# A change to a kernel

A Trainium2 kernel in raw Bass. Each change is traced through the code before it is run; then its result is given, and at the end why.

## The inputs

From the reference program:

~~~python
kernel_name = 'mk_recurrent_d1_jaxref_r4_dee1c3'
_drawn_inputs = setup_inputs
def setup_inputs(seed: int=0):
    np.random.seed(seed)
    _w = jnp.asarray
    def _L0_attn_setup():
        import jax, jax.numpy as jnp
        import numpy as np
        B, S, H = (4, 512, 512)
        key = jax.random.key(seed)
        k1, k2, k3 = jax.random.split(key, 3)
        xav_qkv = float(np.sqrt(6.0 / (H + 3 * H)))
        xav_out = float(np.sqrt(6.0 / (H + H)))
        return {'hidden_states': jax.random.normal(k1, (B, S, H), dtype=jnp.float32), 'w_qkv': jax.random.uniform(k2, (3 * H, H), minval=-xav_qkv, maxval=xav_qkv, dtype=jnp.float32), 'b_qkv': jnp.zeros((3 * H,), dtype=jnp.float32), 'w_out': jax.random.uniform(k3, (H, H), minval=-xav_out, maxval=xav_out, dtype=jnp.float32), 'b_out': jnp.zeros((H,), dtype=jnp.float32)}
    _L0_attn_in = _L0_attn_setup()
    def _L0_ffn_setup():
        import jax, jax.numpy as jnp
        import numpy as np
        TOP_K = 2
        EPS = 1e-06
        key = jax.random.key(seed)
        ks = jax.random.split(key, 5)
        B, S, D, E = (4, 512, 512, 8)
        sd = 1.0 / np.sqrt(D)
        return {'x': jax.random.normal(ks[0], (B, S, D), jnp.float32), 'router_w': jax.random.normal(ks[1], (D, E), jnp.float32) * sd, 'router_b': jnp.zeros((E,), jnp.float32), 'expert_w': jax.random.normal(ks[2], (E, D, D), jnp.float32) * sd, 'expert_b': jnp.zeros((E, D), jnp.float32), 'proj_w': jax.random.normal(ks[3], (D, D), jnp.float32) * sd, 'proj_b': jnp.zeros((D,), jnp.float32), 'norm_w': jnp.ones((D,), jnp.float32)}
    _L0_ffn_in = _L0_ffn_setup()
    _d = {'L0_attn_hidden_states': _L0_attn_in['hidden_states'], 'L0_attn_w_qkv': _L0_attn_in['w_qkv'], 'L0_attn_b_qkv': _L0_attn_in['b_qkv'], 'L0_attn_w_out': _L0_attn_in['w_out'], 'L0_attn_b_out': _L0_attn_in['b_out'], 'L0_ffn_router_w': _L0_ffn_in['router_w'], 'L0_ffn_router_b': _L0_ffn_in['router_b'], 'L0_ffn_expert_w': _L0_ffn_in['expert_w'], 'L0_ffn_expert_b': _L0_ffn_in['expert_b'], 'L0_ffn_proj_w': _L0_ffn_in['proj_w'], 'L0_ffn_proj_b': _L0_ffn_in['proj_b'], 'L0_ffn_norm_w': _L0_ffn_in['norm_w']}
    _x0 = _d['L0_attn_hidden_states']
    _d['L0_attn_hidden_states'] = jax.random.normal(jax.random.fold_in(jax.random.key(seed), 1), (2, 1024, 512), dtype=_x0.dtype)
    del _x0
    return _d
def setup_inputs(seed=0):
    import zlib
    import numpy as np
    out = dict(_drawn_inputs(seed))
    spreads = {'L0_attn_b_qkv': (0.0, 0.1),
     'L0_attn_b_out': (0.0, 0.1),
     'L0_ffn_router_b': (0.0, 0.446),
     'L0_ffn_expert_b': (0.0, 0.8),
     'L0_ffn_proj_b': (0.0, 0.387),
     'L0_ffn_norm_w': (1.0, 0.2)}
    factors = {}
    for name, (base, spread) in spreads.items():
        noise = np.random.default_rng([zlib.crc32(name.encode()), seed]).standard_normal(out[name].shape)
        drawn = base * np.exp(spread * noise) if base else spread * noise
        out[name] = jnp.asarray(drawn.astype(out[name].dtype))
    for name, factor in factors.items():
        out[name] = (out[name] * factor).astype(out[name].dtype)
    return out
~~~

## The kernel

This version passes the check below. Parts that the changes do not touch are left out, as marked.

~~~python
from contextlib import ExitStack
import concourse.bass as bass
from concourse import mybir
P = 128
F32 = mybir.dt.float32
F32R = mybir.dt.float32r
I32 = mybir.dt.int32
ALU = mybir.AluOpType
ACT = mybir.ActivationFunctionType
AX = mybir.AxisListType
ds = bass.ds
LN_EPS = 1e-5
RMS_EPS = 1e-6
RSQRT_SEED = float(0x5F3759DF)
class Chain:
    def __init__(self, eng, sem):
        self.eng, self.sem, self.base, self.k, self.total = eng, sem, 0, 0, 0
# ... lines 18 to 21 left out
    def enter(self, turn, steps):
        self.total = self.base + self.k
        self.base, self.k, self.steps = self.total + turn * steps, 0, steps
    def leave(self, turns):
        assert self.k == self.steps, (self.k, self.steps)
        self.base, self.k = self.total + turns * self.steps, 0
def gated_attention_moe(nc, x, w_qkv, b_qkv, w_out_t, b_out, router_w, router_b,
                        expert_w, expert_b, proj_w, proj_b, norm_w, out):
    B, S, D = x.shape
    E = router_w.shape[1]
    T = B * S
    KC = D // P
    G = T // P
    GB = S // P
    QB = 4
    NB = GB // QB
    NP = E + 2
    SLOT_TILES = 2 * T // P + E
    R, RY = 4, 8
    SPLITS = (0, 1, 2, E - 1, 3, 4, 5, 6, E)
    EARLY = 4
    SCALE = float(D) ** -0.5
    assert D == KC * P == 512 and GB % QB == 0 and SLOT_TILES % 2 == 0
    x_v = x.rearrange("b (t p) h -> b p t h", p=P)
    x_g = x.rearrange("b (t p) h -> (b t) p h", p=P)
    out_g = out.rearrange("b (t p) h -> (b t) p h", p=P)
    wqkv_v = w_qkv.rearrange("(w c p) h -> w p c h", w=3, p=P)
    wout_v = w_out_t.rearrange("(c p) n -> p c n", p=P)
# ... lines 50 to 52 left out
    s_d = nc.dram_tensor("s_scratch", (T, D), F32).ap()
# ... lines 54 to 56 left out
    s_g = s_d.rearrange("(g p) h -> g p h", p=P)
    y_g = y_d.rearrange("(g p) h -> g p h", p=P)
    with ExitStack() as ctx:
        def sb(name, shape, dt=F32, stack=ctx):
            return stack.enter_context(nc.sbuf_tensor(name, shape, dt))
        def sem(name):
            return ctx.enter_context(nc.semaphore(name))
        def sems(name, n):
            return [sem(f"{name}{i}") for i in range(n)]
        ident = sb("ident", [P, P])
        ones = sb("ones", [P, P])
# ... lines 68 to 73 left out
        bcols = sb("bcols", [P, 3, KC])
        tb = sb("tb", [P, KC])
        stats = sb("stats", [P, GB, 6])
# ... lines 77 to 80 left out
        rw = sb("rw", [P, KC, NP])
        rw_hl = sb("rw_hl", [P, KC, 2, NP], F32R)
        rb_bc = sb("rb_bc", [P, NP])
        sbias = sb("sbias", [P, D])
# ... lines 85 to 97 left out
        xb = sb("xb", [P, GB, D])
        wraw = xb[:, :, :].rearrange("p (a c) n -> p a c n", a=2)
        xn = sb("xn", [P, 2, D])
        with ExitStack() as a:
# ... lines 102 to 114 left out
            prob = sb("prob", [P, S], F32, a)
            so = sb("so", [P, 2, D], F32, a)
        with ExitStack() as a:
            raw = [sb(f"raw_{n}", [P, KC, D], F32, a) for n in ("q", "k", "v", "o")]
        with ExitStack() as a:
            sb("raw_qk", [P, 2, KC, D], F32, a)
            xb1 = sb("xb1", [P, GB, D], F32, a)
        xbs = (xb, xb1)
        assert B == 2 and GB == 2 * KC
        with ExitStack() as a:
            W = sb("W", [P, E, 2, KC, D], F32R, a)
            bias_e = sb("bias_e", [P, E, D], F32, a)
# ... lines 127 to 130 left out
        with ExitStack() as a:
            xf = sb("xf", [P, G - R, D], F32, a)
            sf = sb("sf", [P, G - R, D], F32, a)
            yy = sb("yy", [P, G, D], F32, a)
            y1 = sb("y1", [P, RY, D], F32, a)
            y2 = sb("y2", [P, RY, D], F32, a)
            comb = sb("comb", [P, R, D], F32, a)
# ... lines 138 to 143 left out
        x_at = lambda g: xb[:, g, :] if g < R else xf[:, g - R, :]
        s_at = lambda g: xb[:, R + g, :] if g < R else sf[:, g - R, :]
        rows = (xn[:, 0, :], xn[:, 1, :], xg[:, 0, :], xg[:, 1, :])
# ... lines 147 to 152 stand in the diff
            starts = sb("starts", [P, 2, 2 * E], F32, a)
            slots = sb("slots", [P, SLOT_TILES, E], F32, a)
# ... lines 155 to 162 stand in the diff
        fold = sem("fold")
        fold_h = sem("fold_h")
# ... lines 165 to 170 stand in the diff
        xn_st = sems("xn_st", 2)
        t_done = sem("t_done")
# ... lines 173 to 182 left out
        ab_read = sem("ab_read")
        s_done = sem("s_done")
# ... lines 185 to 189 left out
        so_st = sems("so_st", 2)
# ... lines 191 to 197 left out
        we_in = sems("we_in", 2)
        wr_in = sems("wr_in", 2)
# ... lines 200 to 203 left out
        be_in = sem("be_in")
        ix_in = sem("ix_in")
        xg_in = sems("xg_in", 4)
# ... lines 207 to 210 left out
        y_st = sems("y_st", 2)
        fin_x = sems("fin_x", G // R)
        fin_s = sems("fin_s", G // R)
# ... lines 214 to 216 left out
        y_in = sems("y_in", RY)
        y1_done = sem("y1_done")
        c_done = sem("c_done")
# ... lines 220 to 223 left out
        sq_d = sem("sq_d")
        z_done = sem("z_done")
# ... lines 226 to 238 stand in the diff
            return (we_in[k % 2], 16 * (k // 2 + 1)) if k < BY_POOL else (wr_in[k % 2], 16 * ((k - BY_POOL) // 2 + 1))
        def load_raw(eng, k):
            e = SPLITS[k]
            eng.dma_start(wraw[:, k % 2, :, :], expert_v[e] if e < E else proj_v).then_inc(raw_in(k)[0], 16)
        def halves(m):
            k, c = EARLY + m // 2, slice(m % 2 * KC // 2, (m % 2 + 1) * KC // 2)
# ... lines 245 to 247 left out
        def rsqrt(eng, link, r, v, t):
            link(eng.tensor_scalar(r.bitcast(I32), v.bitcast(I32), -0.5, RSQRT_SEED, ALU.mult, ALU.add))
            for _ in range(3):
                link(eng.tensor_tensor(t, r, r, ALU.mult))
                link(eng.tensor_tensor(t, t, v, ALU.mult))
                link(eng.tensor_scalar(t, t, -0.5, 1.5, ALU.mult, ALU.add))
                link(eng.tensor_tensor(r, r, t, ALU.mult))
        @block.sync
# ... lines 256 to 268 stand in the diff
                    .then_inc(x_in[h], 16)
            for b in range(B):
                with sp.Fori(0, GB // 2) as i:
                    for h in range(2):
# ... lines 273 to 283 stand in the diff
                    .then_inc(y_st[h], 16)
            for i in range(PEEL):
# ... lines 286 to 298 stand in the diff
                .then_inc(vec2_in, 16)
            for n in range(1, G // R):
                w, at = slice(R * n, R * n + R), slice(R * n - R, R * n)
                if n > 1:
                    sp.wait_ge(c_done, R * (n - 1))
                sp.dma_start(xf[:, at, :], x_all[:, w, :]).then_inc(fin_x[n], 16)
# ... lines 305 to 311 stand in the diff
                sp.wait_ge(xn_st[q], 8 * G)
                sp.wait_ge(y_st[q], 8 * SLOT_TILES)
        @block.gpsimd
        def _(pool):
            link = Chain(pool, pl)
            pool.memset(ones[:, :], 1.0).then_inc(const, 1)
            link(pool.memset(ident[:, :], 0.0))
            pool.affine_select(out=ident[:, :], in_=ident[:, :], compare_op=ALU.not_equal, fill=1.0,
                               base=0, pattern=[[-1, P]], channel_multiplier=1).then_inc(const, 1)
            pool.wait_ge(const, 1)
            pool.affine_select(out=tri[:, :], in_=ones[:, :], compare_op=ALU.is_gt, fill=0.0,
                               base=0, pattern=[[1, P]], channel_multiplier=-1).then_inc(const, 1)
            pool.iota(rank8[:, :, :], [[0, G], [-1, E]], base=E, channel_multiplier=0,
                      allow_small_or_imprecise_dtypes=True).then_inc(const, 1)
            pool.iota(thr[:, :, :], [[0, E], [P, G]], base=0, channel_multiplier=0,
                      allow_small_or_imprecise_dtypes=True).then_inc(const, 1)
            pool.iota(slot_i[:, :, :], [[1, SLOT_TILES], [0, E]], base=0, channel_multiplier=0,
                      allow_small_or_imprecise_dtypes=True).then_inc(const, 1)
# ... lines 330 to 342 stand in the diff
            pool.wait_ge(routed, 1)
            pool.wait_ge(zero_out, 16)
# ... lines 345 to 348 left out
            def early_low(k):
                e = SPLITS[k]
                pool.wait_ge(e_hi, k + 1)
                pool.tensor_tensor(W[:, e, 1, :, :], wraw[:, k % 2, :, :], W[:, e, 0, :, :], ALU.subtract)\
# ... lines 353 to 362 stand in the diff
                pool.indirect_dma_start(rows[q], None, xn_d,
                                        bass.IndirectOffsetOnAxis(idx[:, q:q + 1], 0)).then_inc(xg_in[q], 16)
            for q in range(2):
                pool.wait_ge(xn_st[q], 8 * G)
# ... lines 367 to 376 stand in the diff
            with pool.Fori(0, SLOT_TILES // 4 - 1) as i:
                link.enter(i, 4)
# ... lines 379 to 381 left out
            link.leave(SLOT_TILES // 4 - 1)
            for q in range(2):
                pool.wait_ge(y_st[q], 8 * SLOT_TILES)
            def gather_y(g, q):
                for n, y in enumerate((y1, y2)):
                    pool.indirect_dma_start(y[:, q, :], None, y_d,
# ... lines 388 to 418 stand in the diff
                nc.scalar.copy(dst, sc[:, (n % 4) // 2, n % 2, :]).then_inc(fold_h, 1)
            for n in range(KC):
                fold_high(n)
            for b in range(B):
                def hi(g, t, h):
                    act.wait_ge(t_done, g + 1)
                    nc.scalar.copy(st_h[:, h, :, :], tp[:, h, :, :]).then_inc(hi_done, 1)
                    act.wait_ge(hi_done, g + 1)
                    nc.scalar.copy(xt_h[:, :, ds(t * P, P)], st_h[:, h, :, :]).then_inc(xh_done, 1)
                def v_hi(g, t, h):
                    act.wait_ge(ab_full, 24 * b + t + 1)
                    nc.scalar.copy(v_h[:, ds(t, 1), :].rearrange("p a n -> p (a n)"), ab[:, h, :]).then_inc(ab_hi, 1)
# ... lines 431 to 433 left out
                with act.Fori(0, GB // 2 - 1) as i:
                    for h in range(2):
                        v_hi(g0 + 2 * i + h, 2 * i + h, h)
# ... lines 437 to 448 stand in the diff
                    act.wait_ge(*raw_in(k))
                    nc.scalar.copy(W[:, e, 0, :, :], wraw[:, k % 2, :, :]).then_inc(e_hi, 1)
                def attention_block(i, route_here=False, tail=False):
                    for c in range(KC):
                        act.wait_ge(ab_full, 24 * b + 8 + 8 * i + c + 1)
                        nc.scalar.activation(t_h[:, c, :], ab[:, c % 2, :], ACT.Identity, bias=tb[:, c:c + 1])\
                            .then_inc(ab_hi, 1)
                    def pt_split(j):
                        act.wait_ge(ptr_done, 1 + g0 + QB * i + j + 1)
                        nc.scalar.copy(pt_h[:, j % 2, :, :], tp[:, :, :, :].rearrange("p a c n -> p (a c) n"))\
                            .then_inc(pt_hi, 1)
                    for j in range(QB):
# ... lines 461 to 464 left out
                        act.wait_ge(mx, g0 + QB * i + j + 1)
                        act.wait_ge(ptr_done, g0 + QB * i + j + 1)
# ... lines 467 to 480 left out
            def g_split(i, h):
                act.wait_ge(g_t, i + 1)
                nc.scalar.copy(st_h[:, h, :, :], tp[:, h, :, :]).then_inc(g_hi, 1)
            def silu(i, h):
                act.wait_ge(ab_read, 2 + 24 * B + i + 1)
                nc.scalar.activation(yt[:, h, :], yt[:, h, :], ACT.Silu).then_inc(silu_d, 1)
            def w_high(m):
                k, whole, high, _ = halves(m)
                act.wait_ge(*raw_in(k))
                nc.scalar.copy(high, whole).then_inc(w_hi, 1)
            def load_next(k):
                act.wait_ge(w_lo, 2 * (k - 1 - EARLY))
                load_raw(act, k)
            act.wait_ge(s_done, G)
# ... lines 495 to 498 left out
            act.wait_ge(ab_full, 24 * B)
# ... lines 500 to 518 left out
            def normalise(g):
                act.wait_ge(fin_x[g // R], 16)
                nc.scalar.activation(yy[:, g, :], x_at(g), ACT.Identity, bias=shift[:, g:g + 1],
                                     scale=rstd[:, g:g + 1]).then_inc(xn_back, 1)
            def c_split(g):
                act.wait_ge(c_t, g + 1)
                nc.scalar.copy(st_h[:, g % 2, :, :], tp[:, g % 2, :, :]).then_inc(c_hi, 1)
            def squares(g):
                act.wait_ge(ab_read, 2 + 24 * B + SLOT_TILES + g + 1)
# ... lines 528 to 534 stand in the diff
            act.wait_ge(vec2_in, 32)
            nc.scalar.copy(pb_h[:, :], pb[:, :]).then_inc(pb_hi, 1)
# ... lines 537 to 541 left out
        def _(dve):
            link = Chain(dve, dv)
# ... lines 544 to 562 stand in the diff
                ve, vo = stats[:, :, 2], stats[:, :, 5]
                m, r = mean[:, g0:g0 + GB], rstd[:, g0:g0 + GB]
# ... lines 565 to 567 left out
                link(vec.tensor_tensor(v, ve, vo, ALU.add))
                link(vec.tensor_scalar(a, a, 0.25, LN_EPS, ALU.mult, ALU.add))
                link(vec.scalar_tensor_tensor(v, v, 1.0 / D, a, ALU.mult, ALU.add))
                link(vec.tensor_tensor(m, me, mo, ALU.add))
# ... lines 572 to 574 left out
            def normalise(b, t, h, first=False):
                g = GB * b + t
                if not first:
                    dve.wait_ge(t_done, g - 1)
                    dve.wait_ge(xn_st[h], 8 * (g - h))
                vec.tensor_scalar(xn[:, h, :], xbs[b][:, ds(t, 1), :].rearrange("p a n -> p (a n)"),
                                  mean[:, ds(g, 1)], rstd[:, ds(g, 1)], ALU.subtract, ALU.mult).then_inc(xn_ready, 1)
            def lo(b, t, h):
# ... lines 583 to 586 left out
                vec.tensor_copy(xt_l[:, :, ds(t * P, P)], st_l[:, h, :, :]).then_inc(xl_done, 1)
            def read_logits(b):
# ... lines 589 to 591 left out
                link(vec.tensor_reduce(L, two.rearrange("p (t a n) -> p t n a", t=GB, a=2), AX.X, ALU.add))
                link(vec.tensor_tensor(L, L, rb_bc[:, :].unsqueeze(1).to_broadcast([P, GB, NP]), ALU.add))
                dve.sem_inc(lg_read, 1)
            def v_lo(b, t, h):
                dve.wait_ge(ab_hi, 16 * b + t + 1)
                vec.tensor_tensor(v_l[:, ds(t, 1), :].rearrange("p a n -> p (a n)"), ab[:, h, :],
                                  v_h[:, ds(t, 1), :].rearrange("p a n -> p (a n)"), ALU.subtract).then_inc(ab_read, 1)
            def fold_low(n):
                dve.wait_ge(fold_h, n + 1)
# ... lines 601 to 615 stand in the diff
                wide = lambda n: route[:, n, :, :]
                per_token = lambda v: v.unsqueeze(2).to_broadcast([P, G, E])
                def best(values, top, last, onehot):
# ... lines 619 to 621 left out
                    link(vec.tensor_reduce(last, wide(0), AX.X, ALU.max))
                    link(vec.tensor_tensor(onehot, rank8[:, :, :], per_token(last), ALU.is_equal))
                best(L, row(0), row(1), wide(1))
                link(vec.scalar_tensor_tensor(wide(2), wide(1), -3e38, L, ALU.mult, ALU.add))
                best(wide(2), row(2), row(1), wide(3))
                vec.tensor_tensor(wide(4), wide(1), wide(3), ALU.add).then_inc(a_done, 1)
# ... lines 628 to 652 left out
                n_tiles, first = small[:, 8, 0:E], small[:, 11, 0:E]
# ... lines 654 to 670 left out
                link(vec.tensor_tensor(wide(7), wide(7), wide(5), ALU.add))
                for onehot, pos in ((wide(1), pos1), (wide(3), pos2)):
                    link(vec.tensor_tensor(wide(8), wide(7), onehot, ALU.mult))
                    link(vec.tensor_reduce(row(1), wide(8), AX.X, ALU.add))
                    link(vec.tensor_copy(pos[:, :], row(1)))
                    at, cell = row(2).bitcast(I32), (cell1 if pos is pos1 else cell2)
                    link(vec.tensor_scalar(at, pos[:, :], P - 1, None, ALU.bitwise_and))
                    link(vec.tensor_scalar(cell[:, :], pos[:, :], P.bit_length() - 1, None, ALU.logical_shift_right))
                    link(vec.scalar_tensor_tensor(cell[:, :], at, float(SLOT_TILES), cell[:, :], ALU.mult, ALU.add))
# ... lines 680 to 685 left out
            batch_stats(0)
            normalise(0, 0, 0, True)
# ... lines 688 to 694 stand in the diff
                with dve.Fori(0, GB // 2 - 1) as i:
                    for h in range(2):
# ... lines 697 to 702 left out
                    v_lo(b, GB - 2 + h, h)
                if b + 1 < B:
# ... lines 705 to 710 stand in the diff
                    normalise(b + 1, 1, 1)
                    fold_low(KC + 3)
                    read_logits(b)
                def attention_block(i, routing=None, tail=False):
# ... lines 715 to 717 left out
                    for c in range(KC):
                        dve.wait_ge(ab_hi, 16 * b + 8 + KC * i + c + 1)
                        vec.scalar_tensor_tensor(t_l[:, c, :], ab[:, c % 2, :], tb[:, c:c + 1], t_h[:, c, :],
                                                 ALU.add, ALU.subtract).then_inc(ab_read, 1)
# ... lines 722 to 724 left out
                    def row_max(j):
                        n = g0 + QB * i + j
                        key = logits[:, ds(n, 1), E:E + 1].rearrange("p a n -> p (a n)")
                        dve.wait_ge(s_done, n + 1)
# ... lines 729 to 732 left out
                    def pt_low(j):
                        dve.wait_ge(pt_hi, g0 + QB * i + j + 1)
                        vec.tensor_tensor(pt_l[:, j % 2, :, :], tp[:, :, :, :].rearrange("p a c n -> p (a c) n"),
                                          pt_h[:, j % 2, :, :], ALU.subtract).then_inc(pt_lo, 1)
                    def attn_out(j):
                        dve.wait_ge(ab_full, 24 * b + 8 + 8 * i + 4 + j + 1)
                        link(vec.reciprocal(small[:, 4 + j, 3:4], small[:, 4 + j, 2:3]))
                        dve.wait_ge(so_st[j % 2], 8 * g0 + 32 * i + 16 * (j // 2) + 16)
                        vec.scalar_tensor_tensor(so[:, j % 2, :], ab[:, j % 2, :], small[:, 4 + j, 3:4], sbias[:, :],
                                                 ALU.mult, ALU.add).then_inc(ab_read, 1)
# ... lines 743 to 776 left out
            def add_bias(i, h, first=False):
                e = dve.value_load(texp[0:1, ds(i, 1)], min_val=0, max_val=E - 1)
                dve.wait_ge(ab_full, 24 * B + i + 1)
                if not first:
                    dve.wait_ge(y_st[h], 8 * (i - h))
                vec.tensor_tensor(yt[:, h, :], ab[:, h, :], bias_e[:, ds(e, 1), :].rearrange("p a n -> p (a n)"),
                                  ALU.add).then_inc(ab_read, 1)
            g_low(0, 0)
            for i in range(PEEL):
                g_low(i + 1, (i + 1) % 2)
                if i == 0:
                    for q in range(2):
                        dve.wait_ge(so_st[q], 16 + 8 * G)
                    dve.wait_ge(be_in, 16)
# ... lines 791 to 800 left out
            def combine(g):
                q = g % RY
                dve.wait_ge(y1_done, g + 1)
                vec.scalar_tensor_tensor(comb[:, g % R, :], y2[:, q, :], w2[:, g:g + 1], y1[:, q, :],
                                         ALU.mult, ALU.add).then_inc(c_done, 1)
# ... lines 806 to 809 left out
            def add_product(g):
                dve.wait_ge(xn_back, g + 1)
                dve.wait_ge(ab_full, 24 * B + SLOT_TILES + g + 1)
                vec.tensor_tensor(yy[:, g, :], ab[:, g % 2, :], yy[:, g, :], ALU.add).then_inc(ab_read, 1)
            def weigh(g):
                dve.wait_ge(sq_d, g + 1)
                vec.tensor_tensor(yy[:, g, :], yy[:, g, :], nrm_bc[:, :], ALU.mult).then_inc(z_done, 1)
            def times_s(g):
# ... lines 818 to 823 stand in the diff
            for step in range(-1, G + LAG):
                for lag, do in ((-1, combine), (0, c_low), (1, add_product), (LAG, times_s), (2, weigh)):
# ... lines 826 to 828 left out
        def _(pe):
# ... lines 830 to 833 left out
            def transpose_tile(src, h):
                for c in range(KC):
# ... lines 836 to 862 stand in the diff
                    pe.wait_ge(xn_ready, g + 1)
                    if not first:
                        pe.wait_ge(lo_done, g - 1)
                    transpose_tile(xn[:, h, :], h).then_inc(t_done, 1)
                def tile_product(g, t, h):
                    pe.wait_ge(lo_done, g + 1)
                    pe.wait_ge(ab_read, 24 * b + t + 1)
                    for c in range(KC):
                        last = product(ab[:, h, :], st_h[:, h, c, :], st_l[:, h, c, :],
                                       nw_h[:, c, :], nw_l[:, c, :], c == 0, c == KC - 1)
                    last.then_inc(ab_full, 1)
                if b:
                    pe.wait_ge(pt_lo, 1 + g0)
# ... lines 876 to 881 stand in the diff
                with pe.Fori(1, GB // 2 - 1) as i:
                    for h in range(2):
                        turn(g0 + 2 * i + h + 1, 1 - h)
                        tile_product(g0 + 2 * i + h, 2 * i + h, h)
# ... lines 886 to 892 stand in the diff
                for m in range(2):
                    keys = slice(m * 512, (m + 1) * 512)
                    logits_t = tp[:, m, :, :].rearrange("p c n -> p (c n)")
                    for c in range(KC):
                        both = rw_hl[:, c, :, :].rearrange("p a n -> p (a n)")
                        last = nc.tensor.matmul(logits_t[0:2 * NP, :], both, xt_h[:, c, keys], start=(c == 0),
# ... lines 899 to 905 left out
                last.then_inc(rt_done, 1)
                def turn_logits():
                    pe.wait_ge(lt_out, b + 1)
                    for t in range(GB):
                        last = nc.tensor.transpose(tp[:, 0, :, :].rearrange("p c n -> p (c n)")[:, 2 * NP * t:2 * NP * (t + 1)],
# ... lines 911 to 917 stand in the diff
                    pe.wait_ge(a_done, 1)
                    chosen = route[:, 4, :, :].rearrange("p g e -> p (g e)")
                    for m, w in enumerate((tri, ones)):
# ... lines 921 to 927 stand in the diff
                        a = g0 + QB * i + j
                        pe.wait_ge(exp_done, a + 1)
                        for c in range(KC):
                            if j == 0:
                                pe.wait_ge(ab_read, use + 2 + c + 1)
                            for m in range(2):
                                last = product(sc[:, j % 2, m, :], t_h[:, c, j * P:(j + 1) * P],
# ... lines 935 to 937 left out
                        last.then_inc(s_done, 1)
                    def turn_probs(j):
                        a = g0 + QB * i + j
                        pe.wait_ge(exp_done, a + 3)
                        pe.wait_ge(pt_lo, a + 1)
                        transpose_tile(prob[:, 0:KC * P], 0)
                        transpose_tile(prob[:, KC * P:2 * KC * P], 1).then_inc(ptr_done, 1)
                    def attend(j):
                        a = g0 + QB * i + j
                        pe.wait_ge(pt_lo, a + 2)
                        pe.wait_ge(ab_read, use + KC + j + 1)
                        for c in range(GB):
                            last = product(ab[:, j % 2, :], pt_h[:, j % 2, c, :], pt_l[:, j % 2, c, :],
                                           v_h[:, c, :], v_l[:, c, :], c == 0, c == GB - 1)
                        last.then_inc(ab_full, 1)
                    for n in range(KC):
                        pe.wait_ge(ab_read, use + n + 1)
                        for c in range(KC):
                            w = slice(n * P, (n + 1) * P)
                            q = ds(i * (QB * P), QB * P)
                            last = product(ab[:, n % 2, :], mw_h[:, c, w], mw_l[:, c, w], xt_h[:, c, q], xt_l[:, c, q],
                                           c == 0, c == KC - 1)
                        last.then_inc(ab_full, 1)
# ... lines 961 to 991 left out
            def expert(i, h):
                e = pe.value_load(texp[0:1, ds(i, 1)], min_val=0, max_val=E - 1)
                pe.wait_ge(g_lo, i + 1)
                pe.wait_ge(ab_read, 24 * B + i + 1)
                for c in range(KC):
                    rh = W[:, ds(e, 1), 0, c, :].rearrange("p a n -> p (a n)")
                    rl = W[:, ds(e, 1), 1, c, :].rearrange("p a n -> p (a n)")
                    last = product(ab[:, h, :], st_h[:, h, c, :], st_l[:, h, c, :], rh, rl, c == 0, c == KC - 1)
                last.then_inc(ab_full, 1)
# ... lines 1001 to 1003 left out
            for i in range(PEEL):
                turn_rows(i + 1, (i + 1) % 4, (i + 1) // 4, i == 0)
                if i == 0:
                    pe.wait_ge(e_lo, EARLY)
                elif i in SPLITS[EARLY:]:
                    pe.wait_ge(w_lo, 2 * (SPLITS.index(i) + 1 - EARLY))
# ... lines 1010 to 1023 left out
            def project(g):
# ... lines 1025 to 1029 left out
                for c in range(KC):
                    last = product(ab[:, h, :], st_h[:, h, c, :], st_l[:, h, c, :],
# ... lines 1032 to 1042 left out
def kernel(**inputs):
# ... lines 1044 to 1048 left out
    D = x.shape[-1]
# ... lines 1050 to 1070 left out
~~~

## The check

Each version is built for the chip and then run in the instruction-level simulator with its race detector on. The run must end, and the outputs must be finite and agree with the reference within bounds. A version can fail by a data race, a semaphore race, a deadlock, NaN or inf, wrong values, a read of memory that it has not written, or a refusal by the build. The simulator fills memory that was never written with NaN and refuses most reads of bytes that still belong to an earlier tile. The race detector takes semaphore waits and drains, with what follows from them, as order. Queue order serves between TensorE's matmuls and transposes, except in the row-tile case below; on another engine it does not order a compute instruction's write after an earlier compute instruction's read, whatever the distance. It also counts as data races, when nothing orders them, two engines on one PSUM bank and 32-partition quadrant, reads included; two matmuls from different row tiles of one tiling mode into one bank and quadrant; and two Pool instructions in which different Q7 cores both read or both write the same 16 partitions, the cores being counted from each operand's start partition. A wait on an engine's compute instruction covers its earlier compute instructions. Most reads of SBUF or PSUM bytes last written under another tensor's name are refused, padding included.

## Change 1, to the kernel above

~~~diff
--- before.py
+++ after.py
@@ -147,6 +147,7 @@
         bvb = prob[:, 0:KC * P].rearrange("p (c n) -> p c n", c=KC)
         bo_bc = so[:, 0, :]
         prod = so[:, 1, 0:KC]
+        bias_rows = prob[0:1, 0:2 * D]
         with ExitStack() as a:
             route = sb("route", [P, 10, G, E], F32, a)
             padded = sb("padded", [P, 2, 2 * G, E], F32, a)
@@ -155,8 +156,10 @@
         sc = ctx.enter_context(nc.psum_tensor("sc", [P, 2, 2, 512], F32))
         tp = ctx.enter_context(nc.psum_tensor("tp", [P, 2, KC, P], F32))
         ab = ctx.enter_context(nc.psum_tensor("ab", [P, 2, D], F32))
-        w_in = sems("w_in", 4)
+        vo_in = sems("vo_in", KC)
+        qk_in = sems("qk_in", 2)
         vec_in = sem("vec_in")
+        rw_in = sem("rw_in")
         x_in = sems("x_in", 2)
         const = sem("const")
         zero_out = sem("zero_out")
@@ -165,6 +168,7 @@
         fold_l = sem("fold_l")
         pre = sem("pre")
         vecs = sem("vecs")
+        rows_out = sem("rows_out")
         pre_done = sem("pre_done")
         dv = sem("dv")
         xn_ready = sem("xn_ready")
@@ -226,13 +230,15 @@
         r_done = sem("r_done")
         g_done = sem("g_done")
         m_done = sem("m_done")
-        o_done = sem("o_done")
+        o_done = sems("o_done", 2)
         o_st = sem("o_st")
         cnt_read = sem("cnt_read")
         block = ctx.enter_context(nc.Block())
         BY_POOL = 6
         LATE = 2 * (len(SPLITS) - EARLY)
         AHEAD = 4
+        RMS = ((0, 4), (4, 8), (8, 12), (12, 14), (14, 16))
+        assert G == 16
         LAG = 8
         PEEL = E
         def raw_in(k):
@@ -256,13 +262,14 @@
         def _(sp):
             sp.sem_inc(so_st[0], 16)
             sp.sem_inc(so_st[1], 16)
-            for n in (2, 3):
-                sp.dma_start(raw[n][:, :, :], wqkv_v[n] if n < 3 else wout_v).then_inc(w_in[n], 16)
+            for c in range(KC):
+                sp.dma_start(raw[2][:, c, :], wqkv_v[2][:, c, :]).then_inc(vo_in[c], 16)
+                sp.dma_start(raw[3][:, c, :], wout_v[:, c, :]).then_inc(vo_in[c], 16)
             for h in range(2):
                 sp.dma_start(xb[:, h * GB // 2:(h + 1) * GB // 2, :], x_v[0][:, h * GB // 2:(h + 1) * GB // 2, :])\
                     .then_inc(x_in[h], 16)
             for n in (0, 1):
-                sp.dma_start(raw[n][:, :, :], wqkv_v[n]).then_inc(w_in[n], 16)
+                sp.dma_start(raw[n][:, :, :], wqkv_v[n]).then_inc(qk_in[n], 16)
             sp.wait_ge(vecs, 1)
             for h in range(2):
                 sp.dma_start(xb1[:, h * GB // 2:(h + 1) * GB // 2, :], x_v[1][:, h * GB // 2:(h + 1) * GB // 2, :])\
@@ -273,11 +280,20 @@
                         sp.wait_ge(xn_ready, GB * b + 2 * i + h + 1)
                         sp.dma_start(xn_g[ds(GB * b + 2 * i + h, 1), :, :].rearrange("a p n -> p (a n)"),
                                      xn[:, h, :]).then_inc(xn_st[h], 16)
-                with sp.Fori(0, NB) as i:
+                def store_out(i, j):
+                    sp.wait_ge(ab_read, 2 + 24 * b + 8 + 8 * i + 4 + j + 1)
+                    sp.dma_start(s_g[ds(GB * b + QB * i + j, 1), :, :].rearrange("a p n -> p (a n)"),
+                                 so[:, j % 2, :]).then_inc(so_st[j % 2], 16)
+                with sp.Fori(0, NB if b + 1 < B else NB - 1) as i:
                     for j in range(QB):
-                        sp.wait_ge(ab_read, 2 + 24 * b + 8 + 8 * i + 4 + j + 1)
-                        sp.dma_start(s_g[ds(GB * b + QB * i + j, 1), :, :].rearrange("a p n -> p (a n)"),
-                                     so[:, j % 2, :]).then_inc(so_st[j % 2], 16)
+                        store_out(i, j)
+            for j in range(QB):
+                if j == 1:
+                    sp.wait_ge(s_done, G)
+                    sp.dma_start(bias_e[:, :, :].rearrange("p e f -> p (e f)"),
+                                 expert_b.rearrange("e f -> (e f)").rearrange("(a n) -> a n", a=1)
+                                 .to_broadcast([P, E * D])).then_inc(be_in, 16)
+                store_out(NB - 1, j)
             def store_y(i, h):
                 sp.wait_ge(silu_d, i + 1)
                 sp.dma_start(y_g[ds(i, 1), :, :].rearrange("a p n -> p (a n)"), yt[:, h, :])\
@@ -286,13 +302,13 @@
                 store_y(i, i % 2)
             x_all, s_all = (v.rearrange("g p n -> p g n") for v in (x_g, s_g))
             sp.wait_ge(w_lo, LATE)
-            for q in range(2):
-                sp.wait_ge(so_st[q], 16 + 8 * G)
             sp.dma_start(xb[:, 0:R, :], x_all[:, 0:R, :]).then_inc(fin_x[0], 16)
-            sp.dma_start(xb[:, R:2 * R, :], s_all[:, 0:R, :]).then_inc(fin_s[0], 16)
             with sp.Fori(PEEL // 2, SLOT_TILES // 2) as i:
                 for h in range(2):
                     store_y(2 * i + h, h)
+            for q in range(2):
+                sp.wait_ge(so_st[q], 16 + 8 * G)
+            sp.dma_start(xb[:, R:2 * R, :], s_all[:, 0:R, :]).then_inc(fin_s[0], 16)
             sp.wait_ge(ab_full, 24 * B + SLOT_TILES)
             sp.dma_start(pb[:, :], proj_b.rearrange("(a n) -> a n", a=1)).then_inc(vec2_in, 16)
             sp.dma_start(nrm_bc[:, :], norm_w.rearrange("(a n) -> a n", a=1).to_broadcast([P, D]))\
@@ -305,7 +321,7 @@
                 sp.wait_ge(c_done, R * (n - 1) + 2)
                 sp.dma_start(sf[:, at, :], s_all[:, w, :]).then_inc(fin_s[n], 16)
             for g in range(G):
-                sp.wait_ge(o_done, g + 1)
+                sp.wait_ge(o_done[g % 2], g // 2 + 1)
                 sp.dma_start(out_g[g], yy[:, g, :]).then_inc(o_st, 16)
             sp.wait_ge(o_st, 16 * G)
             for q in range(2):
@@ -330,13 +346,11 @@
             pool.iota(ids[:, :], [[P, G]], base=0, channel_multiplier=1).then_inc(const, 1)
             link(pool.memset(zeros[:, :], 0))
             pool.dma_start(tab_d.rearrange("(p i) a -> p (i a)", p=P), zeros[:, :]).then_inc(zero_out, 16)
-            pool.dma_start(bcols[:, :, :], b_qkv).then_inc(vec_in, 16)
-            pool.dma_start(bo_bc, b_out.rearrange("(a n) -> a n", a=1).to_broadcast([P, D])).then_inc(vec_in, 16)
             link(pool.memset(rw[:, :, :], 0.0))
             link(pool.memset(rb_bc[:, :], 0.0))
-            pool.dma_start(rw[:, :, 0:E], router_w.rearrange("(c p) e -> p c e", p=P)).then_inc(vec_in, 16)
+            pool.dma_start(rw[:, :, 0:E], router_w.rearrange("(c p) e -> p c e", p=P)).then_inc(rw_in, 16)
             pool.dma_start(rb_bc[:, 0:E], router_b.rearrange("(a n) -> a n", a=1).to_broadcast([P, E]))\
-                .then_inc(vec_in, 16)
+                .then_inc(rw_in, 16)
             pool.wait_ge(xn_ready, GB)
             for k in range(2):
                 load_raw(pool, k)
@@ -353,10 +367,11 @@
                     .then_inc(e_lo, 1)
                 pool.wait_ge(e_lo, k + 1)
                 load_raw(pool, k + 2)
-            for k in range(EARLY):
+            for k in range(2):
                 early_low(k)
             pool.wait_ge(scat, 32 * G)
             pool.dma_start(token[:, :], tab_d.rearrange("(p i) a -> p (i a)", p=P)).then_inc(ix_in, 16)
+            early_low(2)
             def gather(i, q):
                 link(pool.tensor_copy(idx[:, q:q + 1], token[:, ds(i, 1)]))
                 pool.nop(nofuse=True)
@@ -367,10 +382,7 @@
             pool.wait_ge(ix_in, 16)
             gather(0, 0)
             gather(1, 1)
-            pool.wait_ge(s_done, G)
-            pool.dma_start(bias_e[:, :, :].rearrange("p e f -> p (e f)"),
-                           expert_b.rearrange("e f -> (e f)").rearrange("(a n) -> a n", a=1)
-                           .to_broadcast([P, E * D])).then_inc(be_in, 16)
+            early_low(3)
             pool.wait_ge(ptr_done, 1 + G)
             gather(2, 2)
             gather(3, 3)
@@ -388,31 +400,30 @@
                                             bass.IndirectOffsetOnAxis((pos1, pos2)[n][:, g:g + 1], 0))\
                         .then_inc(y_in[q], 16)
             def inverse_rms(n):
-                w = slice(R * n, R * n + R)
-                pool.wait_ge(sq_d, R * n + R)
+                w = slice(*RMS[n])
+                pool.wait_ge(sq_d, w.stop)
                 link(pool.tensor_scalar(small[:, 1, w], small[:, 0, w], 1.0 / D, RMS_EPS, ALU.mult, ALU.add))
                 rsqrt(pool, link, small[:, 2, w], small[:, 1, w], small[:, 3, w])
                 pool.sem_inc(r_done, 1)
             def add_x(g):
                 pool.wait_ge(m_done, g + 1)
-                pool.tensor_tensor(yy[:, g, :], yy[:, g, :], x_at(g), ALU.add).then_inc(o_done, 1)
+                pool.tensor_tensor(yy[:, g, :], yy[:, g, :], x_at(g), ALU.add).then_inc(o_done[g % 2], 1)
             for g in range(G):
                 if g >= RY:
                     pool.wait_ge(c_done, g - RY + 1)
                 gather_y(g, g % RY)
                 if g == RY + R + 1:
                     inverse_rms(0)
-            for n in range(1, G // R):
-                for q in range(2):
-                    add_x(R * (n - 1) + q)
-                inverse_rms(n)
-                for q in range(2, R):
-                    add_x(R * (n - 1) + q)
-            for q in range(R):
-                add_x(G - R + q)
+            for g in range(G - 1):
+                for n in range(1, len(RMS)):
+                    if g == RMS[n][0] - 2:
+                        inverse_rms(n)
+                add_x(g)
         @block.scalar
         def _(act):
             act.sem_inc(exp_done, 2)
+            act.dma_start(bcols[:, :, :], b_qkv).then_inc(vec_in, 16)
+            act.dma_start(bo_bc, b_out.rearrange("(a n) -> a n", a=1).to_broadcast([P, D])).then_inc(vec_in, 16)
             def fold_high(n):
                 act.wait_ge(fold, n + 1)
                 dst = (nw_h if n < KC else mw_h)[:, n % KC, :]
@@ -437,12 +448,14 @@
                         hi(g0 + 2 * i + h + 2, 2 * i + h + 2, h)
                 for h in range(2):
                     v_hi(g0 + GB - 2 + h, GB - 2 + h, h)
+                if b == 0:
+                    act.wait_ge(vecs, 2)
+                    nc.scalar.copy(bias_rows, ab[0:1, :, :].rearrange("p a n -> p (a n)")).then_inc(rows_out, 1)
+                    for n in range(KC, 2 * KC):
+                        fold_high(n)
                 act.wait_ge(rt_done, b + 1)
                 nc.scalar.copy(prob[0:2 * NP, :], tp[0:2 * NP, :, :, :].rearrange("p a c n -> p (a c n)"))\
                     .then_inc(lt_out, 1)
-                if b == 0:
-                    for n in range(KC, 2 * KC):
-                        fold_high(n)
                 def early_high(k):
                     e = SPLITS[k]
                     act.wait_ge(routed, 1)
@@ -528,7 +541,7 @@
                 nc.scalar.activation(sq[:, g % 2, :], yy[:, g, :], ACT.Square,
                                      accum_out=small[:, 0, g:g + 1]).then_inc(sq_d, 1)
             def gate(g):
-                act.wait_ge(r_done, g // R + 1)
+                act.wait_ge(r_done, 1 + [a <= g < b for a, b in RMS].index(True))
                 act.wait_ge(z_done, g + 1)
                 nc.scalar.activation(yy[:, g, :], yy[:, g, :], ACT.Silu, scale=small[:, 2, g:g + 1])\
                     .then_inc(g_done, 1)
@@ -544,19 +557,17 @@
             vec = nc.vector
             dve.sem_inc(ab_read, 2)
             dve.sem_inc(pt_lo, 1)
-            dve.wait_ge(vec_in, 64)
-            dve.wait_ge(const, 7)
+            dve.wait_ge(vec_in, 32)
+            dve.wait_ge(const, 1)
             vec.tensor_tensor(prod, bcols[:, 0, :], bcols[:, 1, :], ALU.mult).then_inc(pre, 1)
             for c in range(KC):
                 vec.tensor_scalar(bvb[:, c, :], ones[:, :], bcols[:, 2, c:c + 1], None, ALU.mult).then_inc(pre, 1)
             def row_stats(b):
-                for h in range(2):
-                    dve.wait_ge(x_in[h], 16 * (b + 1))
-                    with dve.Fori(0, GB // 2) as t:
-                        link.enter(t, 1)
-                        link(vec.bn_stats(stats[:, ds(t + h * (GB // 2), 1), :].rearrange("p a s -> p (a s)"),
-                                          xbs[b][:, ds(t + h * (GB // 2), 1), :].rearrange("p a n -> p (a n)")))
-                    link.leave(GB // 2)
+                for t in range(GB):
+                    if t % (GB // 2) == 0:
+                        dve.wait_ge(x_in[t // (GB // 2)], 16 * (b + 1))
+                    last = vec.bn_stats(stats[:, t, :], xbs[b][:, t, :])
+                link(last)
             def batch_stats(b):
                 g0 = GB * b
                 me, mo = stats[:, :, 1], stats[:, :, 4]
@@ -601,15 +612,18 @@
                 h, l = (nw_h, nw_l) if n < KC else (mw_h, mw_l)
                 vec.tensor_tensor(l[:, n % KC, :], sc[:, (n % 4) // 2, n % 2, :], h[:, n % KC, :], ALU.subtract)\
                     .then_inc(fold_l, 1)
+            def fold_value_bias():
+                dve.wait_ge(vecs, 1)
+                vec.tensor_tensor(sbias[:, :], ab[:, 1, :], bo_bc, ALU.add).then_inc(pre_done, 1)
             def fold_biases():
-                dve.wait_ge(vecs, 1)
+                dve.wait_ge(rw_in, 32)
+                dve.wait_ge(vecs, 3)
                 vec.tensor_copy(tb[:, :], ab[:, 0, 0:KC]).then_inc(pre_done, 1)
                 link(vec.tensor_copy(rw[:, :, E], ab[:, 0, KC:2 * KC]))
                 vec.tensor_reduce(rb_bc[:, E:E + 1], ab[:, 0, 2 * KC:3 * KC], AX.X, ALU.add).then_inc(pre_done, 1)
-                link(vec.tensor_tensor(sbias[:, :], ab[:, 1, :], bo_bc, ALU.add))
                 link(vec.tensor_copy(rw_hl[:, :, 0, :], rw[:, :, :]))
                 vec.tensor_tensor(rw_hl[:, :, 1, :], rw[:, :, :], rw_hl[:, :, 0, :], ALU.subtract).then_inc(pre_done, 1)
-                dve.wait_ge(pre_done, 3)
+                dve.wait_ge(pre_done, 4)
             def choose():
                 L = logits[:, :, 0:E]
                 row = lambda n: small[:, n, :]
@@ -688,7 +702,7 @@
             normalise(0, 1, 1, True)
             for n in range(KC):
                 fold_low(n)
-            fold_biases()
+            fold_value_bias()
             for b in range(B):
                 g0 = GB * b
                 lo(b, 0, 0)
@@ -705,6 +719,7 @@
                     row_stats(b + 1)
                     fold_low(KC)
                     fold_low(KC + 1)
+                    fold_biases()
                     batch_stats(b + 1)
                     fold_low(KC + 2)
                     normalise(b + 1, 0, 0)
@@ -818,6 +833,9 @@
                 dve.wait_ge(fin_s[g // R], 16)
                 dve.wait_ge(g_done, g + 1)
                 vec.tensor_tensor(yy[:, g, :], yy[:, g, :], s_at(g), ALU.mult).then_inc(m_done, 1)
+                if g == G - 1:
+                    dve.wait_ge(m_done, G)
+                    vec.tensor_tensor(yy[:, g, :], yy[:, g, :], x_at(g), ALU.add).then_inc(o_done[g % 2], 1)
             dve.wait_ge(pb_hi, 1)
             vec.tensor_tensor(pb_l[:, :], pb[:, :], pb_h[:, :], ALU.subtract).then_inc(pb_lo, 1)
             vec.tensor_copy(one_row[:, :], ones[0:1, :]).then_inc(pb_lo, 1)
@@ -836,27 +854,28 @@
                     last = nc.tensor.transpose(tp[:, h, c, :], src[:, c * P:(c + 1) * P], ident[:, :])
                 return last
             pe.sem_inc(ptr_done, 1)
-            def fold_weights(first, left, right):
-                for n in range(first, first + KC):
-                    for c in range(KC):
-                        last = nc.tensor.matmul(sc[:, (n % 4) // 2, n % 2, :], left[:, c, (n % KC) * P:(n % KC + 1) * P],
-                                                right[:, c, :], start=(c == 0), stop=(c == KC - 1))
-                    last.then_inc(fold, 1)
-            for n in (2, 3):
-                pe.wait_ge(w_in[n], 16)
-            fold_weights(0, raw[2], raw[3])
+            for c in range(KC):
+                pe.wait_ge(vo_in[c], 32)
+                for n in range(KC):
+                    last = nc.tensor.matmul(sc[:, n // 2, n % 2, :], raw[2][:, c, n * P:(n + 1) * P], raw[3][:, c, :],
+                                            start=(c == 0), stop=(c == KC - 1))
+                    if c == KC - 1:
+                        last.then_inc(fold, 1)
             pe.wait_ge(pre, 1 + KC)
-            for n in (0, 1):
-                pe.wait_ge(w_in[n], 16)
-            for m, (left, col) in enumerate(((raw[1], 0), (raw[0], 1))):
-                for n in range(KC):
-                    for c in range(KC):
-                        nc.tensor.matmul(ab[:, 0, m * KC + n:m * KC + n + 1], left[:, c, n * P:(n + 1) * P],
-                                         bcols[:, col, c:c + 1], start=(c == 0), stop=(c == KC - 1))
-            nc.tensor.matmul(ab[:, 0, 2 * KC:3 * KC], ones[:, :], prod, start=True, stop=True)
             for c in range(KC):
                 last = nc.tensor.matmul(ab[:, 1, :], bvb[:, c, :], raw[3][:, c, :], start=(c == 0), stop=(c == KC - 1))
             last.then_inc(vecs, 1)
+            def bias_products():
+                for m, right in enumerate((raw[1], raw[0])):
+                    for c in range(KC):
+                        last = nc.tensor.matmul(ab[0:1, m, :], bcols[:, m, c:c + 1], right[:, c, :],
+                                                start=(c == 0), stop=(c == KC - 1))
+                last.then_inc(vecs, 1)
+            def turn_biases():
+                pe.wait_ge(rows_out, 1)
+                for n in range(2 * KC):
+                    nc.tensor.transpose(ab[:, 0, n:n + 1], bias_rows[:, n * P:(n + 1) * P], ident[0:1, 0:1])
+                nc.tensor.matmul(ab[:, 0, 2 * KC:3 * KC], ones[:, :], prod, start=True, stop=True).then_inc(vecs, 1)
             for b in range(B):
                 g0 = GB * b
                 def turn(g, h, first=False):
@@ -876,6 +895,7 @@
                 turn(g0, 0, b == 0)
                 if b == 0:
                     pe.wait_ge(fold_l, KC)
+                    pe.wait_ge(pre_done, 1)
                 for h in range(2):
                     turn(g0 + h + 1, 1 - h, b == 0 and h == 0)
                     tile_product(g0 + h, h, h)
@@ -886,7 +906,19 @@
                 turn(g0 + GB - 1, 1)
                 for h in range(2):
                     tile_product(g0 + GB - 2 + h, GB - 2 + h, h)
-                pe.wait_ge(pre_done, 3)
+                pe.wait_ge(ab_read, 2 + 24 * b + GB)
+                if b == 0:
+                    for n in range(2):
+                        pe.wait_ge(qk_in[n], 16)
+                    bias_products()
+                    for n in range(KC):
+                        for c in range(KC):
+                            last = nc.tensor.matmul(sc[:, n // 2, n % 2, :], raw[0][:, c, n * P:(n + 1) * P],
+                                                    raw[1][:, c, :], start=(c == 0), stop=(c == KC - 1))
+                        last.then_inc(fold, 1)
+                        if n == 1:
+                            turn_biases()
+                    pe.wait_ge(pre_done, 4)
                 pe.wait_ge(lo_done, g0 + GB)
                 pe.wait_ge(xh_done, g0 + GB)
                 pe.wait_ge(xl_done, g0 + GB)
@@ -911,7 +943,6 @@
                                                    prob[0:2 * NP, t * P:(t + 1) * P], ident[0:2 * NP, 0:2 * NP])
                     last.then_inc(lt_back, 1)
                 if b == 0:
-                    fold_weights(KC, raw[0], raw[1])
                     turn_logits()
                     pe.wait_ge(fold_l, 2 * KC)
                 def count_chosen():
@@ -921,7 +952,6 @@
                         dst = tp[:, m, :, :].rearrange("p c n -> p (c n)")[:, 0:G * E]
                         last = nc.tensor.matmul(dst, w[:, :], chosen, start=True, stop=True)
                     last.then_inc(cnt, 1)
-                pe.wait_ge(ab_read, 2 + 24 * b + GB)
                 def attention_block(i, route_here=False):
                     use = 24 * b + 8 + 8 * i
                     def scores(j):
~~~

### Trace

1. The hunks, in order.
 - Names: `bias_rows` is a one-partition view of `prob`. `w_in` becomes `vo_in` and `qk_in`; `rw_in` and `rows_out` are new. `o_done` becomes two semaphores, and `RMS` sets unequal groups.
 - Sync: v/o weights load by chunk, `bias_e` moves here from Pool, `fin_s[0]` moves later, and output stores wait on `o_done[g % 2]`.
 - Pool: `bcols` and `bo_bc` move to ScalarE. `early_low` calls are spread out, `inverse_rms` uses `RMS`, and the last `add_x` leaves.
 - ScalarE: two DMAs, the `bias_rows` copy, and an earlier `fold_high`.
 - VectorE: `const` wait 7 becomes 1, `bn_stats` is unrolled, `fold_value_bias` is split off, and the last x add arrives.
 - TensorE: chunk-major v/o fold, `bias_products`, `turn_biases`, and an earlier q/k fold.

2. Chunk-major fold. For c=0, n=0..3 start groups in `sc[:, n // 2, n % 2, :]`. Each slice is 512 fp32, one 2 KiB bank, so four open groups sit in four banks. The Trainium skill's PSUM page says a first matmul clears the bits of its own bank only, so c=1..3 accumulate correctly. `vo_in[c]` gets 2×16 and is waited at 32, the full total.

3. Does the `xb1` load overwrite `raw[2]` or `raw[3]` too early? It waits `vecs` 1. That increment is on the last `bvb` by `raw[3]` matmul, after the whole v/o fold on TensorE, so it does not. `raw[0]` and `raw[1]` are now read before the logits, where the q/k fold used to follow `turn_logits()`, so their lifetime shortens.

4. Biases. `bias_products` puts raw[1] by bcols 0 in `ab[0:1,0,:]` and raw[0] by bcols 1 in `ab[0:1,1,:]`, after `ab_read` 2+8. ScalarE waits `vecs` 2 and copies 1024 floats to `prob[0:1]`. `bvb` shares `prob`, but its readers ended by `vecs` 1. TensorE waits `rows_out` 1, then transposes eight [1,128] pieces to columns 0..7 with `ident[0:1, 0:1]`. Columns 0..3 feed `tb` and 4..7 feed `rw[:, :, E]`, as before. `ones` by `prod` fills 8..11 and gives `vecs` 3. VectorE waits 3 before its `ab` read.

5. Could that exchange deadlock? TensorE folds n=0,1 of q/k, then waits `rows_out`, which needs only `vecs` 2. `fold_low(KC)` and `fold_low(KC + 1)` need those two folds. `fold_biases` then needs `vecs` 3, which TensorE issues before its `pre_done` 4 wait. `pre_done` runs 1 (sbias), 2 (tb), 3 (rb_bc), 4 (rw_hl). No cycle. The next write of `prob` on ScalarE follows `rt_done`, after the transposes.

6. `const` 7 to 1. `ones` is increment 1; `ident` is increment 2, from `affine_select`. Do later readers stay ordered? For VectorE, `rw_in` 32 comes from DMAs that Pool issues after linked memsets, which follow the iotas, so `rank8` and the rest are covered. TensorE reads `ident` in the first `transpose_tile`, which waits `xn_ready`, and the old route through `pre` now covers only `ones`. Any direct TensorE wait on `const` could stand only in lines 830 to 833, which are left out. This stays an open danger and is not decided by the printed lines.

7. `row_stats`: eight `bn_stats` write separate `stats[:, t, :]`, and the link on the last covers the earlier ones. `x_in` waits 16·(b+1) at t=0 and t=4, as before.

8. `bias_e` on Sync. At j=1 it waits `s_done` G, the same wait as on Pool. It also follows `store_out(NB - 1, 0)`, whose `ab_read` wait covers the earlier VectorE work. `store_out` is traced with b=1 left from the loop, hence g 12..15. `be_in` is still waited at 16 by VectorE.

9. `fin_s[0]` after the store loop still follows `w_lo` LATE and waits both `so_st` at 16+8·16=144. `fin_x[0]` reads x only, so it needs no `so_st`.

10. `RMS` progress. Pool calls `inverse_rms(1)` at g=2, (2) at g=6, (3) at g=10, (4) at g=12. The second call needs `sq_d` 8, whose last product is in VectorE step 8, while `times_s(1)` is in step 9. The call at g=12 needs `sq_d` 16 (product in step 16), and gates 14 and 15 need `r_done` 5. Gates 12 and 13 need `r_done` 4, given at g=10. No cycle appears.

11. `o_done`. Pool's `add_x(g)` runs for g=0..14 and increments `o_done[g % 2]`. On `o_done[1]` that is g=1,3,5,7,9,11,13: seven increments. VectorE adds the eighth, for g=15: `.then_inc(o_done[g % 2], 1)`. Sync waits `o_done[1]` at 7 before it stores `yy[:, 13, :]`, and at 8 before 15.

12. Can VectorE's increment arrive before Pool's for g=13? VectorE's last add waits `m_done` 16, its own semaphore. `times_s(15)` waits `fin_s[3]` and `g_done` 16. `gate(15)` waits `r_done` 5, which Pool gives inside `inverse_rms(4)`, before `add_x(12)`. So the latest Pool work that VectorE has behind it precedes `add_x(12)`, and `add_x(13)` may still be pending. Nothing printed makes VectorE or ScalarE wait on a later Pool instruction. Sync stores do not gate VectorE either.

13. Consequence: with Pool's six increments (1..11) plus VectorE's one, `o_done[1]` is 7. The wait for g=13 passes, and Sync may store `yy[:, 13, :]` before x is added. The parity split separates 14 from 15 but leaves 13 and 15 on one semaphore. The other suspect, `o_done[0]`, has Pool as its only writer. The final wait at 8 needs all increments and is sound.

14. The last add's own data: `xf` for g=15 is behind `fin_x[3]` through `xn_back` 16, and the add waits `m_done` before rewriting `yy`. The data is ordered; the shared count is not.

15. Weighing. The fault shown by printed lines is the wait `o_done[1]` at 7, which Pool's seventh or VectorE's increment can meet with no order between them. The `ident` read after `const` 1 would be an earlier data race if lines 830 to 833 hold no wait, and those lines are unseen. The folds, biases and RMS regrouping close. The forecast is a semaphore race.

Verdict before the run: it fails with a semaphore race (chance of passing: 17 in 100).

### Result

The version failed with a data race.

~~~text
RaceCondition: Single-core race (core 0)
READ(ident) without proper synchronization with prior op WRITE(ident) which is Pool instruction #8, but this READ is only synchronized with Pool instructions through #5.
Prior Instruction I-297 :  PL TensorScalarAffineSelect out=[dt.float32@ident_set:[[128, 128], [1, 128]]] in=[R[Pool_val_1065353216_298], dt.float32@ident_set:[[128, 128], [1, 128]]] base=0 pattern=[[-1, 128]] channel_multiplier=1 compare_op=AluOpType.not_equal fill_value=nan  update:S[const]++1
Current Instruction I-2653 :  PE Matmult wait:S[xn_ready]>=1 out=[dt.float32@tp_set:[[1024, 128], [1, 128]]] in=[dt.float32@ident_set:[[128, 128], [1, 128]], dt.float32@xn_set:[[1024, 128], [1, 128]]] start_tensor_calc=True stop_tensor_calc=True is_transpose=True tile_size=(128, 128) tile_position=(0, 0) 
~~~

## Trying a fix

Step 6 holds: I-2653 waits `xn_ready` 1, reaching Pool #5 but not #8, I-297, the second `const` increment. TensorE needs its own full `const` wait before transposing. Steps 12 and 13 hold too: `o_done[1]` mixes writers, so each writer gets its own semaphore.

~~~diff
--- before.py
+++ after.py
@@ -322,5 +322,5 @@
                 sp.dma_start(sf[:, at, :], s_all[:, w, :]).then_inc(fin_s[n], 16)
             for g in range(G):
-                sp.wait_ge(o_done[g % 2], g // 2 + 1)
+                sp.wait_ge(o_done[g // (G - 1)], g % (G - 1) + 1)
                 sp.dma_start(out_g[g], yy[:, g, :]).then_inc(o_st, 16)
             sp.wait_ge(o_st, 16 * G)
@@ -408,5 +408,5 @@
             def add_x(g):
                 pool.wait_ge(m_done, g + 1)
-                pool.tensor_tensor(yy[:, g, :], yy[:, g, :], x_at(g), ALU.add).then_inc(o_done[g % 2], 1)
+                pool.tensor_tensor(yy[:, g, :], yy[:, g, :], x_at(g), ALU.add).then_inc(o_done[0], 1)
             for g in range(G):
                 if g >= RY:
@@ -836,5 +836,5 @@
                 if g == G - 1:
                     dve.wait_ge(m_done, G)
-                    vec.tensor_tensor(yy[:, g, :], yy[:, g, :], x_at(g), ALU.add).then_inc(o_done[g % 2], 1)
+                    vec.tensor_tensor(yy[:, g, :], yy[:, g, :], x_at(g), ALU.add).then_inc(o_done[1], 1)
             dve.wait_ge(pb_hi, 1)
             vec.tensor_tensor(pb_l[:, :], pb[:, :], pb_h[:, :], ALU.subtract).then_inc(pb_lo, 1)
@@ -862,4 +862,5 @@
                     if c == KC - 1:
                         last.then_inc(fold, 1)
+            pe.wait_ge(const, 7)
             pe.wait_ge(pre, 1 + KC)
             for c in range(KC):
~~~

Seven is the full `const` total from Pool, and Pool waits for nothing from TensorE to reach it, so the wait orders `ident` and `tri` without a cycle. Pool now gives `o_done[0]` 15 increments for tiles 0 to 14, and VectorE gives `o_done[1]` one for tile 15; the Sync counts match. The remaining risk is a second race in the moved `bias_e` load or the bias exchange, where left-out lines matter. A pass is likely. Chance of passing: 77 in 100.

The patched version failed with a semaphore race.

~~~text
SemaphoreRace: SP (I-67) increments semaphore 108:x_in0 from 16 to 32 and is not ordered after DVE (I-1396)'s wait for it >= 16, which can be met by SP (I-62) (incremented it to 16) and also by this update: on hardware the wait may pass after either.
~~~

### A second try, on top of the first

The first fault is gone and another that it hid now shows. I-62 is Sync's `xb` load for h=0, which brings `x_in[0]` to 16; I-67 is its `xb1` load, which brings it to 32; I-1396 is VectorE's wait in `row_stats(0)`. I-67 waits only `vecs` 1. Formerly TensorE waited for both q/k loads, queued behind the x loads, before `vecs` 1; the change moved those waits past it. Now only `vo_in` and `pre` precede it, so I-67 is ordered after neither VectorE's wait nor I-62's increment. As long as both loads raise `x_in[h]` and VectorE waits for 16, the repair must supply one of these orders. A Sync wait for `x_in[h]` at 16 before each `xb1` load gives the second for both halves, since h=1 has the same slip, and keeps the q/k waits late.

~~~diff
--- before.py
+++ after.py
@@ -273,4 +273,5 @@
             sp.wait_ge(vecs, 1)
             for h in range(2):
+                sp.wait_ge(x_in[h], 16)
                 sp.dma_start(xb1[:, h * GB // 2:(h + 1) * GB // 2, :], x_v[1][:, h * GB // 2:(h + 1) * GB // 2, :])\
                     .then_inc(x_in[h], 16)
~~~

Each second `x_in[h]` increment now follows the first, which VectorE's wait for 16 counts, so that wait cannot be met early. The first loads depend on nothing later, so no deadlock arises; the totals stay 32. No semaphore and no memory is added. The risk is another order that the old q/k waits before `vecs` 1 supplied, or a fault in the moved `bias_e` or `fin_s[0]` load. A pass is more likely than not. Chance of passing: 74 in 100.

The patched version passed the check.

The run confirms the two orders that its messages asked for; the patched version was not run on a chip. The patch cures both faults and keeps the change's loads and folds. `pe.wait_ge(const, 7)` adds some order: the `bvb` products behind it need only `ones`. The first try says that TensorE needs the full `const` wait; for `ident` alone the second increment is enough. The `o_done` split was not tested alone. The second try says "only `vo_in` and `pre` precede it"; the first patch's `const` 7 also does.

## Why change 1 failed

The rule is the check's: semaphore waits and drains, with what follows from them, order the engines. Before the change, VectorE's `const` wait for 7 reached TensorE through `pre` and `xn_ready`, so all seven of Pool's `const` increments stood before the first transpose.

The second fault turns on a count. For a wait for at least a count, an increment that it did not count is safe when ordered after the wait, or after the increments that the wait counted. TensorE's removed q/k waits before `vecs` 1 are what supplied the latter before the change, since Sync issued those loads behind the first x loads. Issue order alone is not completion order: as the Trainium skill's DMA page has it, each DMA engine's semaphore write lands after all its earlier writes, and by their 128 partitions all these loads run on the same 16 engines. That this supplied the order is inferred from the removed lines; the message shows only that it is missing. The v/o loads stand ahead of the x loads, so their waits say nothing about them.

A chip has the same hole at `ident`: nothing holds TensorE back if Pool is late. Pool starts this work early, so a bad read may be rare; not run.

The trace in hindsight. Step 6 reached the first cause, then left it undecided on a possible wait. Step 15 ranked the `o_done` race above it, though the transpose comes at the kernel's start and the store of `yy[:, 13, :]` at its end. The printed code was enough to lean the other way: `product` is called throughout TensorE's code and defined nowhere in it, so the few left-out lines before `transpose_tile` are likely its definition. The `rw_in` argument in step 6 serves VectorE; it reaches TensorE with `pre_done` 4, after batch 0's turns.

The trace missed the second fault. Step 3 asked only whether the `xb1` load overwrites weights too early, and step 7 checked the `x_in` wait values "as before", without asking what orders the second increments.

Steps 11 to 13 recount correctly, and by the rule on counts that race is real in the failing version, unless a left-out wait of VectorE or ScalarE orders VectorE's last add after `add_x(13)` or after Sync's wait for 7. No message named it: the first run stopped earlier, and the later ones had the split.

Step 3 has one false detail: the q/k fold did not follow `turn_logits()`. The removed `fold_weights(KC, raw[0], raw[1])` stood just before that call, after the logits products. The conclusion that the fold now comes before the logits holds.

To carry over. When a wait on one engine is lowered or moved, list every other engine that got its order through it, and check both the first read of each buffer and the next increment of each semaphore that it no longer covers. Rank a fault at the kernel's start above one at its end.
